# A change to a kernel

A Trainium2 kernel in raw Bass. Each change is traced through the code before it is run; then its result is given, and at the end why.

## The inputs

The reference program's inputs, by name, type and shape:

~~~text
L0_attn_x: float32 [8, 512, 128]
L0_attn_wq: float32 [128, 128]
L0_attn_bq: float32 [128]
L0_attn_wk: float32 [128, 128]
L0_attn_bk: float32 [128]
L0_attn_wv: float32 [128, 128]
L0_attn_bv: float32 [128]
L0_attn_wp: float32 [128, 128]
L0_attn_bp: float32 [128]
L0_ffn_weight: float32 [128, 128]
L0_ffn_bias: float32 [128]
~~~

## The kernel

This version passes the check below. Parts that the changes do not touch are left out, as marked.

~~~python
from contextlib import ExitStack
import numpy as np
import concourse.bass as bass
from concourse import mybir
F32 = mybir.dt.float32
F32R = mybir.dt.float32r
BF16 = mybir.dt.bfloat16
U32 = mybir.dt.uint32
ALU = mybir.AluOpType
ACT = mybir.ActivationFunctionType
X = mybir.AxisListType.X
P = 128
BLOCK = 32
# ... lines 14 to 16 left out
N_HEAD = 16
# ... lines 18 to 21 left out
def build_layer(nc, x, xT_in, proj_wT, ffn_w, bias_cols, bias_rows, tables, out):
    B, T, C = x.shape
    H, D = N_HEAD, C // N_HEAD
    NT = T // P
    NP = H // 2
    NG = H // 4
    SLOTS = 10
    NB = C // BLOCK
    VW = 32
# ... lines 31 to 33 left out
    with ExitStack() as ctx:
# ... lines 35 to 38 left out
        def sem(name):
            return ctx.enter_context(nc.semaphore(name))
# ... lines 41 to 60 left out
        ks = [sb(f"ks{i}", [P, NP, 2, T], F32R) for i in range(2)]
# ... lines 62 to 64 left out
        prob = [sb(f"prob{i}", [P, SLOTS, T]) for i in range(2)]
# ... lines 66 to 68 left out
        backT = sb("backT", [P, T])
# ... lines 70 to 73 left out
        rstd = sb("rstd", [P, 2, NT])
        nmr = sb("nmr", [P, 2, NT])
        x1 = sb("x1", [P, NT, P])
# ... lines 77 to 79 left out
        mxs = sb("mxs", [P, NT * NB])
        mxi = sb("mxi", [P, NT * NB])
        xq = sb("xq", [P, NT * NB, BLOCK])
        mag = sb("mag", [P, 2, NT * NB, BLOCK])
        rnd = sb("rnd", [P, 2, NT * NB, BLOCK])
        x2 = sb("x2", [P, NT, P])
# ... lines 86 to 91 left out
        ones_in = [sem(f"ones_in{i}") for i in range(2)]
# ... lines 93 to 100 left out
        cleared_stacks = sem("cleared_stacks")
        ones_set = sem("ones_set")
# ... lines 103 to 114 left out
        exp_full = sem("exp_full")
        exp_done = sem("exp_done")
# ... lines 117 to 125 left out
        nmr1_done = sem("nmr1_done")
        x1_done = sem("x1_done")
        amax_done = sem("amax_done")
        mxs_done = sem("mxs_done")
        mxi_done = sem("mxi_done")
        xq_done = sem("xq_done")
# ... lines 132 to 138 stand in the diff
        x1b_done = sem("x1b_done")
        st2_done = sem("st2_done")
        mv2_done = sem("mv2_done")
        vpe2_done = sem("vpe2_done")
        rstd2_done = sem("rstd2_done")
        nmr2_done = sem("nmr2_done")
        x2_done = sem("x2_done")
# ... lines 146 to 148 left out
        EXP_SCALE = float(np.float32(1.0 / np.sqrt(D)))
        N_FIRST, N_CONST = 4, 3
        PARTS_OUT = (16 * 3, 16 * 2)
        Q_STACKED, K_STACKED = 16 * 6, 16 * 4
        MISC = [((0, 1), "linear"), ((0, 3), "max"), ((0, 5), "q"), ((0, 7), "v"), ((0, 9), "y"),
# ... lines 154 to 169 stand in the diff
        FIRST_LOOPED, END_LOOPED = 2, B - 3
        def is_at(b, *ns):
            return isinstance(b, int) and b in ns
        def has_front(b):
            return not is_at(b, B - 2, B - 1)
        def misc_order(b):
# ... lines 176 to 182 stand in the diff
                if first and (what in BACK or what == "y" and g == 0):
                    if what == "y_back":
                        order.append(((g, k), "weights"))
                    continue
                order.append(((g, k), what))
            return order
        def place(what, g=None):
            return [at for at, w in MISC if w == what and g in (None, at[0])][0]
        class Use:
# ... lines 192 to 195 left out
            def filled(self, eng):
                eng.wait_ge(self.full, self.before + 1)
            def emptied(self, eng):
                eng.wait_ge(self.free, self.before + 1)
            def take(self, eng):
                if not (isinstance(self.before, int) and self.before == 0):
                    eng.wait_ge(self.free, self.before)
        BEFORE = {what: Use(i, (0, 0)) for i, what in enumerate(["q0", "k0", "v", "q1", "k1", "max"])}
        def uses_before(b):
            counts = [len(BEFORE)] + [len(misc_order(a)) for a in range(b)]
            return [sum((n + 1 - bank) // 2 for n in counts) for bank in range(2)]
        def misc_use(b, what, g=None):
            at = [place_at for place_at, _ in misc_order(b)].index(place(what, g))
            if isinstance(b, int):
                return Use(at, uses_before(b))
# ... lines 211 to 217 stand in the diff
            return max_ps[m % 3], m - before
        def head(g, c):
            return 2 * g + c // 2, c % 2
        def at_hand(eng, count):
# ... lines 222 to 224 left out
            eng.reg_mov(reg, count)
            return eng.snap(reg)
# ... lines 227 to 230 left out
        def send_max_rows(sp, b, g, use, par):
            use.emptied(sp)
            for s in range(2):
                sp.dma_start(qs[par][64 * s + 32:64 * s + 33, 2 * g:2 * g + 2, :].bitcast(F32),
                             maxrow[8 * s:8 * s + 8, g % 2, :].bitcast(F32)).then_inc(maxrow_in, 16)
        def load_residual(sp, b):
            if not (is_at(b, 0)):
                sp.wait_ge(mv1_done, b)
            sp.dma_start(x_res[:, :, :], x_tiles[b]).then_inc(res_loaded, 16)
        def write_parts(sp, f, which):
            dram = (q_dram, k_dram)[which]
            ready = at_hand(sp, 2 * f + 1 + which)
            if not is_at(f, 0):
                sp.wait_ge((q_stacked, k_stacked)[which], (Q_STACKED, K_STACKED)[which] * f)
            sp.wait_ge(lo_done, ready)
            for part, src in enumerate((part_hi[:, which, :].bitcast(F32), rot_b[:, which, :],
                                        part_hi[:, which, :].bitcast(F32))[:3 - which]):
                sp.dma_start(dram[part].rearrange("d h t -> (d h) t"), src).then_inc(parts_out[which], 16)
        def stack(sp, f, par, which):
            dram = (q_dram, k_dram)[which]
            arrived = at_hand(sp, PARTS_OUT[which] * (f + 1))
            if is_at(f, 0, 1):
                sp.wait_ge(cleared_stacks, 3 * (f + 1))
            elif which == 0:
                sp.wait_ge(exp_full, NG * SLOTS * (f - 1))
            sp.wait_ge(parts_out[which], arrived)
            for s in range(2):
                for r in range(2):
                    rows = slice(64 * s + 16 * r, 64 * s + 16 * r + 16)
                    part = r if which == 0 else 0
                    src = dram[part:part + 2, :, NP * s:NP * s + NP, :].rearrange("r d p t -> (r d) p t")
                    if which == 0:
                        sp.dma_start(qs[par][rows, :, :].bitcast(F32), src).then_inc(q_stacked, 16)
                    else:
                        sp.dma_start(ks[par][rows, :, s, :].bitcast(F32), src).then_inc(k_stacked, 16)
                if which == 0:
                    m = 64 * s + 32
                    sp.dma_start(qs[par][m:m + 1, :, :].bitcast(F32),
                                 ks[par][m + 8:m + 9, :, s, :].bitcast(F32)).then_inc(q_stacked, 16)
        def stack_ones(sp, par):
            sp.wait_ge(ones_set, 1)
            sp.wait_ge(cleared_stacks, 3 * (par + 1))
            for s in range(2):
                m = 64 * s + 32
                sp.dma_start(ks[par][m:m + 1, :, s, :].bitcast(F32), prob[0][0:NP, 0, :]).then_inc(ones_in[par], 16)
        def store(sp, b):
            sp.wait_ge(x2_done, b + 1)
            sp.dma_start(out_tiles[b], x2[:, :, :]).then_inc(stored, 16)
        @block.sync
        def _(sp):
            count_regs[0] = sp.alloc_register("count_at_hand")
            sp.dma_start(xT[0][:, :], xT_in[0]).then_inc(first_in, 16)
            sp.dma_start(wT[:, :, :], proj_wT).then_inc(first_in, 16)
            sp.dma_start(tab[:, 0:2 * T], tables[:, 0:2 * T]).then_inc(const_in, 16)
            sp.dma_start(xT[1][:, :], xT_in[1]).then_inc(x_loaded, 16)
            write_parts(sp, 0, 0)
            stack(sp, 0, 0, 0)
# ... lines 288 to 295 stand in the diff
                if not is_at(b, B - 1):
                    stack(sp, b + 1, 1 - par, 0)
                send_max_rows(sp, b, 1, misc_use(b, "max", 0), par)
                if not is_at(b, 0):
                    load_residual(sp, b - 1)
                if not is_at(b, B - 1):
                    stack(sp, b + 1, 1 - par, 1)
                send_max_rows(sp, b, 2, misc_use(b, "max", 1), par)
                if has_front(b):
                    write_parts(sp, b + 2, 0)
                if not is_at(b, 0, 1):
                    store(sp, b - 2)
                send_max_rows(sp, b, 3, misc_use(b, "max", 2), par)
                if has_front(b):
                    write_parts(sp, b + 2, 1)
                if not is_at(b, B - 1):
                    send_max_rows(sp, b + 1, 0, misc_use(b, "max", 3), 1 - par)
            body(0, 0)
            body(1, 1)
            with sp.Fori(FIRST_LOOPED, END_LOOPED, 2) as i:
                body(i, 0)
                body(i + 1, 1)
            body(B - 2, 0)
# ... lines 319 to 324 stand in the diff
            eng.wait_ge(sine_done, 2 * f + 1 + which)
            eng.tensor_tensor(rot_a[:, which, :], rot_a[:, which, :], rot_b[:, which, :], ALU.add)\
                .then_inc(rotated, 1)
        def split_lo(eng, f, which):
# ... lines 329 to 334 stand in the diff
                use.take(pe)
                for i in range(NT):
                    last = nc.tensor.transpose(use.ps[:, i * P:(i + 1) * P], src(i), ident)
                last.then_inc(use.full, 1)
            def project_front(f, use, w, par):
                if not is_at(f, 0):
# ... lines 341 to 344 left out
            def token_rows(use, source, weights):
                use.take(pe)
                for i in range(NT):
                    last = nc.tensor.matmul(use.ps[:, i * P:(i + 1) * P], source[:, i * P:(i + 1) * P],
                                            weights, start=True, stop=True)
                last.then_inc(use.full, 1)
            def score_unit(b, g, u, par):
                n = SLOTS * NG * b + SLOTS * g + u
                bank, ago = max_bank(g, u)
                if u == 0 and g == 0 and is_at(b, 1):
                    pe.wait_ge(ones_in[1], 16 * 2)
# ... lines 356 to 378 left out
            def softmax_bank(b, g, k, par):
                n = NG * SLOTS * b + SLOTS * g + k
                if k == 0:
                    pe.wait_ge(maxrow_in, 32 * (NG * b + g + 1))
# ... lines 383 to 390 left out
                for c, j, at in parts:
                    p, s = head(g, c)
                    last = nc.tensor.matmul(exp_ps[k % 2][:, at:at + T - j * P],
                                            ks[par][:, p, s, j * P:(j + 1) * P],
                                            qs[par][:, p, j * P:T], start=True, stop=True)
                last.then_inc(exp_full, 1)
            def value_part(b, g, j, par):
# ... lines 398 to 401 left out
                for c in range(4):
# ... lines 403 to 410 left out
                    last = nc.tensor.matmul(val_ps[32 * c:32 * c + VW, j * P:T],
                                            val[par][:, j, 4 * g + c, :], pr, start=j == 0, stop=j == 2,
                                            skip_group_check=True)
                if j == 2:
                    last.then_inc(val_full, 1)
            def turn_max(b, g, use):
                pe.wait_ge(max_done, SLOTS * (NG * b + g + 1))
# ... lines 418 to 420 left out
            def turn_y(b, g, use):
                pe.wait_ge(y_copied, NG * b + g + 1)
# ... lines 423 to 429 left out
            def turn_xd(b, use):
                pe.wait_ge(xd_done, b + 1)
                transposes(use, lambda i: rnd[:, 1, NB * i:NB * (i + 1), :].rearrange("p n c -> p (n c)"))
            def linear(use, turned):
                turned.emptied(pe)
                token_rows(use, backT, fwT[:, :])
# ... lines 436 to 447 left out
            pe.wait_ge(ones_in[0], 16 * 2)
# ... lines 449 to 453 left out
            def body(b, par):
                first = is_at(b, 0)
                order = dict(misc_order(b))
                for g in range(NG):
                    for k in range(SLOTS):
# ... lines 459 to 469 left out
                        what = order.get((g, k))
                        if what == "max":
                            turn_max(*((b, g + 1) if g < NG - 1 else (b + 1, 0)), misc_use(b, what, g))
                        if what == "y":
                            turn_y(*((b, g - 1) if g > 0 else (b - 1, NG - 1)), misc_use(b, what, g))
                        if what == "v":
                            token_rows(misc_use(b, "v"), xT[1 - par], wT[:, WV, :])
                        if what in ("q", "k"):
                            project_front(b + 2, misc_use(b, what), WQ if what == "q" else WK, par)
                        if what == "weights":
                            turn_weights(misc_use(b, "y_back"))
                        if what == "y_back":
                            turn_y_back(misc_use(b, "y_back"), misc_use(b, "y", 0))
                        if what == "project":
                            project_out(misc_use(b, "project"), misc_use(b, "y_back"))
                        if what == "xd":
                            turn_xd(b - 1, misc_use(b, "xd"))
                        if what == "linear":
                            linear(misc_use(b, "linear"), misc_use(b - 1, "xd"))
            body(0, 0)
            body(1, 1)
            with pe.Fori(FIRST_LOOPED, END_LOOPED, 2) as i:
                body(i, 0)
# ... lines 493 to 502 stand in the diff
            linear(TAIL["linear"], TAIL["xd"])
        @block.scalar
        def _(act):
            def copy_misc(use, dst, width=T):
                use.filled(act)
                nc.scalar.activation(dst, use.ps[:, 0:width], ACT.Copy).then_inc(use.free, 1)
            def swap(f, use, which):
                use.filled(act)
                if not is_at(f, 0):
                    act.wait_ge(parts_out[which], PARTS_OUT[which] * f)
                for to, at in ((0, 64), (64, 0)):
                    last = nc.scalar.activation(rot_b[to:to + 64, which, :], use.ps[at:at + 64, :], ACT.Copy)
                last.then_inc(swapped, 1)
# ... lines 516 to 518 left out
            def max_rows(b, g, use):
                n = NG * b + g
                use.filled(act)
                if not (is_at(b, 0) and g == 0):
                    act.wait_ge(maxrow_in, 32 * n)
                nc.scalar.activation(maxrow[:, g % 2, :], use.ps[0:16, 0:P], ACT.Copy).then_inc(use.free, 1)
            def exponentials(b, g, k):
                n = NG * SLOTS * b + SLOTS * g + k
                act.wait_ge(exp_full, n + 1)
                if k == 0 and not (is_at(b, 0) and g < 2):
                    act.wait_ge(val_full, NG * b + g - 1)
                nc.scalar.activation(prob[g % 2][:, k, :], exp_ps[k % 2][:, :], ACT.Exp,
                                     scale=EXP_SCALE).then_inc(exp_done, 1)
            def copy_y(b, g):
# ... lines 533 to 544 stand in the diff
            act.dma_start(brow[:, :, :], bias_rows).then_inc(const_in, 16)
            act.dma_start(fw[:, :, :], ffn_w.rearrange("o (n c) -> o n c", c=BLOCK)).then_inc(const_in, 16)
            swap(0, BEFORE["q0"], 0)
            swap(0, BEFORE["k0"], 1)
# ... lines 549 to 556 stand in the diff
            max_rows(0, 0, BEFORE["max"])
            def body(b, par):
                order = dict(misc_order(b))
                for g in range(NG):
                    for k in range(SLOTS):
                        exponentials(b, g, k)
                        if order.get((g, k)) == "max":
                            if g < NG - 1:
                                max_rows(b, g + 1, misc_use(b, "max", g))
                            else:
                                max_rows(b + 1, 0, misc_use(b, "max", g))
                        if k == 7 and not (is_at(b, 0) and g == 0):
                            copy_y(*((b, g - 1) if g > 0 else (b - 1, NG - 1)))
                        if has_front(b):
                            if (g, k) == ACT_AT["q_swap"]:
                                swap(b + 2, misc_use(b, "q"), 0)
                            if (g, k) == ACT_AT["k_swap"]:
                                swap(b + 2, misc_use(b, "k"), 1)
                            if (g, k) == ACT_AT["q_hi"]:
                                split_hi(b + 2, 0)
                            if (g, k) == ACT_AT["k_hi"]:
                                split_hi(b + 2, 1)
                        if is_at(b, 0):
                            if (g, k) == ACT_AT["y_back"]:
                                copy_misc(misc_use(b, "y_back"), fwT[:, :], P)
                        else:
# ... lines 583 to 593 stand in the diff
                body(i, 0)
                body(i + 1, 1)
# ... lines 596 to 609 stand in the diff
            ready_reg = dve.alloc_register("stats_ready")
            def rotate_cos(f, use, which):
                dve.wait_ge(swapped, 2 * f + 1 + which)
                w = 2 * which
                V.scalar_tensor_tensor(rot_a[:, which, :], use.ps[:, :], bcol[:, w:w + 1], cos,
                                       ALU.add, ALU.mult).then_inc(use.free, 1)
            def rotate_sin(f, which):
                dve.wait_ge(swapped, 2 * f + 1 + which)
                w = 2 * which + 1
                V.scalar_tensor_tensor(rot_b[:, which, :], rot_b[:, which, :], bcol[:, w:w + 1], sin,
                                       ALU.add, ALU.mult).then_inc(sine_done, 1)
            def set_values(f, use, par):
# ... lines 622 to 624 left out
                else:
                    dve.wait_ge(val_full, NG * (f - 1))
                bias = brow[:, 0, :].rearrange("p (a h d) -> p a h d", a=1, d=D).broadcast_to([P, NT, H, D])
                V.tensor_tensor(val[par][:, :, :, 0:D],
                                use.ps[:, :].rearrange("p (i h d) -> p i h d", i=NT, d=D), bias,
                                ALU.add).then_inc(use.free, 1)
            def row_maxima(b, g, u):
                dve.wait_ge(max_full, SLOTS * NG * b + SLOTS * g + u + 1)
# ... lines 633 to 646 left out
            def norm_y(b, g, use):
                use.filled(dve)
                src = use.ps[:, :].rearrange("p (i c w) -> p i c w", i=NT, w=VW)
                V.reciprocal(rden[:, :, :], src[:, :, :, D]).then_inc(rden_set, 1)
                dve.wait_ge(rden_set, NG * b + g + 1)
                r = rden[:, :, :].rearrange("p i (c a) -> p i c a", a=1).broadcast_to([P, NT, 4, D])
                V.tensor_tensor(y_tok[:, :, 4 * g:4 * g + 4, :], src[:, :, :, 0:D], r, ALU.mult)\
                    .then_inc(use.free, 1)
            def add_residual(b, use, h, other, other_ready):
                use.filled(dve)
                dve.wait_ge(other_ready, b + 1)
                if h is x2:
                    dve.wait_ge(stored, 16 * b + 1)
                V.tensor_tensor(h[:, :, :], use.ps[:, :].rearrange("p (i c) -> p i c", i=NT), other[:, :, :],
                                ALU.add).then_inc(use.free, 1)
            def row_stats(b, use, which, h, st_done):
                use.emptied(dve)
                for i in range(NT):
                    last = V.bn_stats(stats[:, which, i, :], h[:, i, :])
                last.then_inc(st_done, 1)
            def moments(b, which, st_done, mv_done):
                ready = b + 1
                if not isinstance(b, int):
                    dve.reg_mov(ready_reg, ready)
                    ready = dve.snap(ready_reg)
                dve.wait_ge(first_in, 16 * N_FIRST)
                dve.wait_ge(st_done, ready)
                for i in range(NT):
                    last = V.bn_aggr(mv[:, which, i, :], stats[:, which, i, :])
                last.then_inc(mv_done, 1)
            def shift(b, which, rstd_done, done):
# ... lines 678 to 683 stand in the diff
                                ALU.max, apply_absolute_value=True).then_inc(amax_done, 1)
                dve.wait_ge(amax_done, b + 1)
                V.tensor_scalar(mxs[:, :], amax[:, :], 1.0 / FP6_MAX, SCALE_FLOOR, ALU.mult, ALU.max)\
                    .then_inc(mxs_done, 1)
                dve.wait_ge(mxs_done, b + 1)
                V.reciprocal(mxi[:, :], mxs[:, :]).then_inc(mxi_done, 1)
            def binades(b):
                dve.wait_ge(xq_done, b + 1)
                V.tensor_scalar(mag[:, 1, :, :].bitcast(U32), xq[:, :, :].bitcast(U32), EXPONENT_BITS, None,
                                ALU.bitwise_and).then_inc(expo_done, 1)
            def magic(b):
                dve.wait_ge(expo_done, b + 1)
                V.tensor_scalar(mag[:, 0, :, :], mag[:, 1, :, :], 1.0, MAGIC, ALU.max, ALU.mult)
                V.tensor_scalar(mag[:, 1, :, :], mag[:, 1, :, :], 1.0, MAGIC_ODD, ALU.max, ALU.mult)\
                    .then_inc(mag_done, 1)
            def lower(b):
                dve.wait_ge(rnd_done, b + 1)
                V.tensor_tensor(rnd[:, 0, :, :], rnd[:, 0, :, :], rnd[:, 1, :, :], ALU.min)\
                    .then_inc(min_done, 1)
            def quantize_weights():
                amx, scl, inv = fw_s[:, 0, :], fw_s[:, 1, :], fw_s[:, 2, :]
                a, m, r, o = (fw_t[:, i, :, :] for i in range(4))
                def spread(v):
                    return v.rearrange("p (n a) -> p n a", a=1).broadcast_to([P, NB, BLOCK])
                def step(n, ins):
                    ins.then_inc(fw_step, 1)
                    dve.wait_ge(fw_step, n)
                step(1, V.tensor_reduce(amx, fw[:, :, :], X, ALU.max, apply_absolute_value=True))
                step(2, V.tensor_scalar(scl, amx, 1.0 / FP6_MAX, SCALE_FLOOR, ALU.mult, ALU.max))
                step(3, V.reciprocal(inv, scl))
                step(4, V.tensor_tensor(a, fw[:, :, :], spread(inv), ALU.mult))
                step(5, V.tensor_scalar(m.bitcast(U32), a.bitcast(U32), EXPONENT_BITS, None, ALU.bitwise_and))
                step(6, V.tensor_scalar(m, m, 1.0, None, ALU.max))
                step(7, V.scalar_tensor_tensor(r, m, MAGIC, a, ALU.mult, ALU.add))
                step(8, V.scalar_tensor_tensor(r, m, -MAGIC, r, ALU.mult, ALU.add))
                step(9, V.scalar_tensor_tensor(o, m, MAGIC_ODD, a, ALU.mult, ALU.add))
                step(10, V.scalar_tensor_tensor(o, m, -MAGIC_ODD, o, ALU.mult, ALU.add))
                step(11, V.tensor_tensor(o, o, r, ALU.min))
                step(12, V.tensor_tensor(o, o, spread(scl), ALU.mult))
            V.memset(ks[0][:, :, 0, :].bitcast(F32), 0.0).then_inc(cleared_stacks, 1)
            dve.wait_ge(first_in, 16 * N_FIRST)
            dve.wait_ge(const_in, 16 * N_CONST)
            for which, use in enumerate((BEFORE["q0"], BEFORE["k0"])):
                rotate_cos(0, use, which)
                rotate_sin(0, which)
                rotate_sum(dve, 0, which)
# ... lines 730 to 739 stand in the diff
                row_maxima(0, 1, u)
            def body(b, par):
                first, last = is_at(b, 0), is_at(b, B - 1)
                order = dict(misc_order(b))
                for g in range(NG):
                    for k in range(SLOTS):
                        if g < 2:
                            row_maxima(b, g + 2, k)
                        elif not last:
                            row_maxima(b + 1, g - 2, k)
                        what = order.get((g, k))
                        if what == "y":
                            norm_y(*((b, g - 1) if g > 0 else (b - 1, NG - 1)), misc_use(b, "y", g))
                        if has_front(b):
                            for which, name in enumerate("qk"):
                                if (g, k) == DVE_AT[name + "_cos"]:
                                    rotate_cos(b + 2, misc_use(b, name), which)
                                if (g, k) == DVE_AT[name + "_sin"]:
                                    rotate_sin(b + 2, which)
                        if what == "v":
                            set_values(b + 1, misc_use(b, "v"), 1 - par)
                        if what == "project":
                            add_residual(b - 1, misc_use(b, "project"), x1, x_res, xb_done)
                        if what == "linear":
                            add_residual(b - 2, misc_use(b, "linear"), x2, x1_bias, x1b_done)
                        if not first:
                            if (g, k) == DVE_AT["stats1"]:
                                row_stats(b - 1, misc_use(b, "project"), 0, x1, st1_done)
                            if (g, k) == DVE_AT["moments1"]:
                                moments(b - 1, 0, st1_done, mv1_done)
                            if (g, k) == DVE_AT["shift1"]:
                                shift(b - 1, 0, rstd1_done, nmr1_done)
# ... lines 772 to 775 left out
                            if (g, k) == DVE_AT["magic"]:
                                magic(b - 1)
                            if (g, k) == DVE_AT["lower"]:
                                lower(b - 1)
                        if not is_at(b, 0, 1):
                            if (g, k) == DVE_AT["stats2"]:
                                row_stats(b - 2, misc_use(b, "linear"), 1, x2, st2_done)
                            if (g, k) == DVE_AT["moments2"]:
                                moments(b - 2, 1, st2_done, mv2_done)
                            if (g, k) == DVE_AT["shift2"]:
                                shift(b - 2, 1, rstd2_done, nmr2_done)
            body(0, 0)
            body(1, 1)
            with dve.Fori(FIRST_LOOPED, END_LOOPED, 2) as i:
                body(i, 0)
# ... lines 791 to 813 stand in the diff
            ready_reg = gp.alloc_register("mask_ready")
            def mask(b, g, m):
                n = NG * SLOTS * b + SLOTS * g
                ready = n + 2 * m + 2
                if not isinstance(n, int):
                    gp.reg_mov(ready_reg, ready)
                    ready = gp.snap(ready_reg)
                gp.wait_ge(masks_cast, 3)
                gp.wait_ge(exp_done, ready)
                pr = prob[g % 2]
# ... lines 824 to 830 left out
                G.affine_select(out=at, in_=at, compare_op=ALU.is_ge, fill=0.0, base=0, pattern=pattern,
                                channel_multiplier=-1).then_inc(masked, 1)
            def bias_residual(b):
                gp.wait_ge(res_loaded, 16 * (b + 1))
                if not (is_at(b, 0)):
                    gp.wait_ge(mv1_done, b)
                bias = brow[:, 1, :].rearrange("p (a c) -> p a c", a=1).broadcast_to([P, NT, P])
                G.tensor_tensor(x_res[:, :, :], x_res[:, :, :], bias, ALU.add).then_inc(xb_done, 1)
            def deviation(b, which, ready, mid, done):
                gp.wait_ge(ready, b + 1)
# ... lines 841 to 851 stand in the diff
                    gp.wait_ge(mv2_done, b)
                bias = brow[:, 2, :].rearrange("p (a c) -> p a c", a=1).broadcast_to([P, NT, P])
                G.tensor_tensor(x1_bias[:, :, :], x1[:, :, :], bias, ALU.add).then_inc(x1b_done, 1)
            def round_add(b, odd):
# ... lines 856 to 868 stand in the diff
            G.memset(eps4[:, :], LN_EPS).then_inc(constants_set, 1)
            G.memset(half4[:, :], -0.5).then_inc(stored, 1)
            for v in val:
                last = G.memset(v[:, :, :, D:VW], 1.0)
            last.then_inc(constants_set, 1)
            gp.wait_ge(first_in, 16 * N_FIRST)
            G.tensor_copy(ident_bf[:, :], ident).then_inc(masks_cast, 1)
            for w in range(2):
                G.tensor_copy(causal_bf[:, w, :], causal).then_inc(masks_cast, 1)
            rotate_sum(gp, 1, 0)
            rotate_sum(gp, 1, 1)
            split_lo(gp, 1, 0)
            split_lo(gp, 1, 1)
            for h in range(2):
                G.memset(ks[1][:, :, h, :].bitcast(F32), 0.0).then_inc(cleared_stacks, 1)
            G.memset(qs[1][:, :, :].bitcast(F32), 0.0).then_inc(cleared_stacks, 1)
            def body(b, par):
                for g in range(NG):
                    for k in range(SLOTS):
                        if k % 2 == 1:
                            mask(b, g, k // 2)
                        if has_front(b):
                            if (g, k) == POOL_AT["q_sum"]:
                                rotate_sum(gp, b + 2, 0)
                            if (g, k) == POOL_AT["k_sum"]:
                                rotate_sum(gp, b + 2, 1)
                            if (g, k) == POOL_AT["q_lo"]:
                                split_lo(gp, b + 2, 0)
                            if (g, k) == POOL_AT["k_lo"]:
                                split_lo(gp, b + 2, 1)
                        if not is_at(b, 0):
                            if (g, k) == POOL_AT["bias1"]:
                                bias_residual(b - 1)
# ... lines 902 to 908 stand in the diff
                                round_add(b - 1, 1)
                            if (g, k) == POOL_AT["sub_even"]:
                                round_sub(b - 1, 0)
# ... lines 912 to 918 stand in the diff
                            deviation(b - 2, 1, mv2_done, vpe2_done, rstd2_done)
            body(0, 0)
            body(1, 1)
            with gp.Fori(FIRST_LOOPED, END_LOOPED, 2) as i:
                body(i, 0)
# ... lines 924 to 938 stand in the diff
    D = C // N_HEAD
    half = D // 2
    i = np.arange(half, dtype=np.float32)
    theta = (np.float32(1.0) / np.power(np.float32(10000.0), np.float32(2.0) * i / np.float32(D))).astype(np.float32)
# ... lines 943 to 945 left out
    d2, odd = p % (C // 2) // N_HEAD, p // (C // 2)
    cos = c[:, d2].T
    sin = s[:, d2].T * np.where(odd == 0, -1.0, 1.0).astype(np.float32)[:, None]
# ... lines 949 to 951 left out
def kernel(L0_attn_x, L0_attn_wq, L0_attn_bq, L0_attn_wk, L0_attn_bk, L0_attn_wv, L0_attn_bv, L0_attn_wp,
# ... lines 953 to 956 left out
    B, T, C = x.shape
    D = C // N_HEAD
# ... lines 959 to 978 left out
~~~

## The check

Each version is built for the chip and then run in the instruction-level simulator with its race detector on. The run must end, and the outputs must be finite and agree with the reference within bounds. A version can fail by a data race, a semaphore race, a deadlock, NaN or inf, wrong values, a read of memory that it has not written, or a refusal by the build. The simulator fills memory that was never written with NaN and refuses most reads of bytes that still belong to an earlier tile.

## Change 1, to the kernel above

~~~diff
--- before.py
+++ after.py
@@ -132,7 +132,7 @@
         expo_done = sem("expo_done")
         mag_done = sem("mag_done")
         add_done = sem("add_done")
-        even_done = sem("even_done")
+        tail_step = sem("tail_step")
         rnd_done = sem("rnd_done")
         min_done = sem("min_done")
         xd_done = sem("xd_done")
@@ -154,16 +154,16 @@
                 ((1, 1), "y_back"), ((1, 3), "max"), ((1, 5), "project"), ((1, 7), "k"), ((1, 9), "y"),
                 ((2, 3), "max"), ((2, 9), "y"),
                 ((3, 3), "max"), ((3, 8), "xd"), ((3, 9), "y")]
-        ACT_AT = {"q_swap": (0, 5), "k_swap": (1, 7), "y_back": (1, 1), "q_hi": (1, 4), "k_hi": (2, 5),
+        ACT_AT = {"q_swap": (0, 5), "k_swap": (1, 7), "y_back": (1, 1), "q_hi": (1, 4), "k_hi": (2, 4),
                   "xd": (3, 8), "norm1": [(2, 0), (2, 1), (2, 2), (2, 3)],
                   "norm2": [(0, 8), (0, 9), (1, 0), (1, 2)]}
         DVE_AT = {"stats2": (0, 3), "moments2": (0, 4), "q_cos": (0, 6), "q_sin": (0, 7),
                   "shift2": (0, 8), "stats1": (1, 6), "moments1": (1, 7), "k_cos": (1, 8),
                   "k_sin": (2, 1), "shift1": (2, 0), "block_scales": (2, 4), "binades": (2, 6),
-                  "magic": (2, 8), "lower": (3, 3)}
+                  "magic": (2, 7), "lower": (3, 3)}
         POOL_AT = {"deviation2": (0, 6), "q_sum": (1, 0), "bias1": (1, 2), "q_lo": (1, 6),
-                   "deviation1": (1, 8), "k_sum": (2, 2), "over_scales": (2, 4), "k_lo": (2, 6),
-                   "add_even": (2, 8), "add_odd": (2, 9), "sub_even": (3, 0), "sub_odd": (3, 2),
+                   "deviation1": (1, 8), "k_sum": (2, 2), "over_scales": (2, 4), "k_lo": (2, 4),
+                   "add_even": (2, 7), "add_odd": (2, 8), "sub_even": (2, 9), "sub_odd": (3, 1),
                    "dequantize": (3, 4), "bias2": (3, 6)}
         FRONT = ["q", "k"]
         BACK = ["y_back", "project", "xd", "linear"]
@@ -176,7 +176,7 @@
             first, last = is_at(b, 0), is_at(b, B - 1)
             order = []
             for (g, k), what in MISC:
-                if what in FRONT and not has_front(b) or last and (what == "v" or what == "max" and g == NG - 1):
+                if what in FRONT and not has_front(b) or last and (what in ("v", "xd") or what == "max" and g == NG - 1):
                     continue
                 if what == "linear" and is_at(b, 1):
                     continue
@@ -211,7 +211,7 @@
             looped = uses_before(FIRST_LOOPED)
             return Use(at, [looped[bank] + (b - FIRST_LOOPED) * ((len(MISC) + 1 - bank) // 2) for bank in range(2)])
         TAIL = {what: Use(i, uses_before(B))
-                for i, what in enumerate(["linear_before", "y", "y_back", "project", "xd", "linear"])}
+                for i, what in enumerate(["xd_before", "y", "linear_before", "y_back", "project", "xd", "linear"])}
         def max_bank(g, u):
             m = SLOTS * (g % 2) + u
             before = [j for j in range(m - 2 * SLOTS, m) if (j % (2 * SLOTS)) % 3 == m % 3][-1]
@@ -288,8 +288,8 @@
             stack_ones(sp, 0)
             write_parts(sp, 1, 0)
             write_parts(sp, 1, 1)
+            send_max_rows(sp, 0, 0, BEFORE["max"], 0)
             stack_ones(sp, 1)
-            send_max_rows(sp, 0, 0, BEFORE["max"], 0)
             def body(b, par):
                 if has_front(b):
                     load_x(sp, b + 2, par, BEFORE["v"] if is_at(b, 0) else misc_use(b - 1, "v"))
@@ -319,6 +319,7 @@
             body(B - 1, 1)
             load_residual(sp, B - 1)
             store(sp, B - 2)
+            sp.wait_ge(tail_step, 4)
             store(sp, B - 1)
             sp.wait_ge(stored, 16 * B + 1)
         def rotate_sum(eng, f, which):
@@ -329,6 +330,15 @@
             eng.wait_ge(hi_done, 2 * f + 1 + which)
             eng.tensor_tensor(rot_b[:, which, :], rot_a[:, which, :], part_hi[:, which, :].bitcast(F32),
                               ALU.subtract).then_inc(lo_done, 1)
+        def over_scales(eng, b):
+            eng.wait_ge(mxi_done, b + 1)
+            inv = mxi[:, :].rearrange("p (n a) -> p n a", a=1).broadcast_to([P, NT * NB, BLOCK])
+            eng.tensor_tensor(xq[:, :, :], x1[:, :, :].rearrange("p i (n c) -> p (i n) c", c=BLOCK), inv,
+                            ALU.mult).then_inc(xq_done, 1)
+        def dequantize(eng, b):
+            eng.wait_ge(min_done, b + 1)
+            s = mxs[:, :].rearrange("p (n a) -> p n a", a=1).broadcast_to([P, NT * NB, BLOCK])
+            eng.tensor_tensor(rnd[:, 1, :, :], rnd[:, 0, :, :], s, ALU.mult).then_inc(xd_done, 1)
         @block.tensor
         def _(pe):
             def transposes(use, src):
@@ -493,10 +503,11 @@
                 body(i + 1, 1)
             body(B - 2, 0)
             body(B - 1, 1)
-            linear(TAIL["linear_before"], misc_use(B - 1, "xd"))
             for j in (0, 1, 3, 2):
                 value_part(B - 1, NG - 1, j, 1)
+            turn_xd(B - 2, TAIL["xd_before"])
             turn_y(B - 1, NG - 1, TAIL["y"])
+            linear(TAIL["linear_before"], TAIL["xd_before"])
             turn_y_back(TAIL["y_back"], TAIL["y"])
             project_out(TAIL["project"], TAIL["y_back"])
             turn_xd(B - 1, TAIL["xd"])
@@ -533,12 +544,12 @@
                 n = NG * b + g
                 act.wait_ge(val_full, n + 1)
                 nc.scalar.activation(y_raw[:, g % 2, :], val_ps[:, :], ACT.Copy).then_inc(y_copied, 1)
-            def norm(b, which, h, i, ready, done):
-                if i == 0:
-                    act.wait_ge(ready, b + 1)
-                one = nc.scalar.activation(h[:, i, :], h[:, i, :], ACT.Identity,
-                                           bias=nmr[:, which, i:i + 1], scale=rstd[:, which, i:i + 1])
-                if i == NT - 1:
+            def norm(b, which, h, tiles, ready, done, last=True):
+                act.wait_ge(ready, b + 1)
+                for i in tiles:
+                    one = nc.scalar.activation(h[:, i, :], h[:, i, :], ACT.Identity,
+                                               bias=nmr[:, which, i:i + 1], scale=rstd[:, which, i:i + 1])
+                if last:
                     one.then_inc(done, 1)
             act.dma_start(tab[:, 2 * T:], tables[:, 2 * T:]).then_inc(first_in, 16)
             act.dma_start(bcol[:, :], bias_cols).then_inc(first_in, 16)
@@ -549,8 +560,8 @@
             split_hi(0, 0)
             split_hi(0, 1)
             write_parts(act, 0, 1)
+            swap(1, BEFORE["q1"], 0)
             stack(act, 0, 0, 1)
-            swap(1, BEFORE["q1"], 0)
             swap(1, BEFORE["k1"], 1)
             split_hi(1, 0)
             split_hi(1, 1)
@@ -583,11 +594,13 @@
                             if (g, k) == ACT_AT["y_back"]:
                                 copy_misc(misc_use(b, "y_back"), backT[:, :])
                             if (g, k) in ACT_AT["norm1"]:
-                                norm(b - 1, 0, x1, ACT_AT["norm1"].index((g, k)), nmr1_done, x1_done)
-                            if (g, k) == ACT_AT["xd"]:
+                                i = ACT_AT["norm1"].index((g, k))
+                                norm(b - 1, 0, x1, [i], nmr1_done, x1_done, i == NT - 1)
+                            if (g, k) == ACT_AT["xd"] and not is_at(b, B - 1):
                                 copy_misc(misc_use(b, "xd"), backT[:, :])
                         if not is_at(b, 0, 1) and (g, k) in ACT_AT["norm2"]:
-                            norm(b - 2, 1, x2, ACT_AT["norm2"].index((g, k)), nmr2_done, x2_done)
+                            i = ACT_AT["norm2"].index((g, k))
+                            norm(b - 2, 1, x2, [i], nmr2_done, x2_done, i == NT - 1)
             body(0, 0)
             body(1, 1)
             with act.Fori(FIRST_LOOPED, END_LOOPED, 2) as i:
@@ -596,14 +609,12 @@
             body(B - 2, 0)
             body(B - 1, 1)
             copy_y(B - 1, NG - 1)
-            for i in range(NT):
-                norm(B - 2, 1, x2, i, nmr2_done, x2_done)
+            copy_misc(TAIL["xd_before"], backT[:, :])
             copy_misc(TAIL["y_back"], backT[:, :])
-            for i in range(NT):
-                norm(B - 1, 0, x1, i, nmr1_done, x1_done)
+            norm(B - 1, 0, x1, (0, 1), nmr1_done, x1_done)
+            norm(B - 2, 1, x2, range(NT), nmr2_done, x2_done)
             copy_misc(TAIL["xd"], backT[:, :])
-            for i in range(NT):
-                norm(B - 1, 1, x2, i, nmr2_done, x2_done)
+            norm(B - 1, 1, x2, (0, 1), nmr2_done, x2_done)
         @block.vector
         def _(dve):
             V = nc.vector
@@ -678,6 +689,11 @@
                 dve.wait_ge(rstd_done, b + 1)
                 V.scalar_tensor_tensor(nmr[:, which, :], mv[:, which, :, 0], -1.0, rstd[:, which, :],
                                        ALU.mult, ALU.mult).then_inc(done, 1)
+            def norm_rest(which, h):
+                for i in (2, 3):
+                    last = V.tensor_scalar(h[:, i, :], h[:, i, :], rstd[:, which, i:i + 1],
+                                           nmr[:, which, i:i + 1], ALU.mult, ALU.add)
+                last.then_inc(tail_step, 1)
             def block_scales(b):
                 dve.wait_ge(x1_done, b + 1)
                 V.tensor_reduce(amax[:, :], x1[:, :, :].rearrange("p i (n c) -> p (i n) c", c=BLOCK), X,
@@ -730,10 +746,10 @@
             split_lo(dve, 0, 0)
             split_lo(dve, 0, 1)
             set_values(0, BEFORE["v"], 0)
+            quantize_weights()
             for which, use in enumerate((BEFORE["q1"], BEFORE["k1"])):
                 rotate_cos(1, use, which)
                 rotate_sin(1, which)
-            quantize_weights()
             for u in range(SLOTS):
                 row_maxima(0, 0, u)
             for u in range(SLOTS):
@@ -791,23 +807,34 @@
                 body(i + 1, 1)
             body(B - 2, 0)
             body(B - 1, 1)
+            norm_y(B - 1, NG - 1, TAIL["y"])
             add_residual(B - 2, TAIL["linear_before"], x2, x1_bias, x1b_done)
-            row_stats(B - 2, TAIL["linear_before"], 1, x2, st2_done)
-            moments(B - 2, 1, st2_done, mv2_done)
-            shift(B - 2, 1, rstd2_done, nmr2_done)
-            norm_y(B - 1, NG - 1, TAIL["y"])
             add_residual(B - 1, TAIL["project"], x1, x_res, xb_done)
             row_stats(B - 1, TAIL["project"], 0, x1, st1_done)
             moments(B - 1, 0, st1_done, mv1_done)
+            row_stats(B - 2, TAIL["linear_before"], 1, x2, st2_done)
+            moments(B - 2, 1, st2_done, mv2_done)
             shift(B - 1, 0, rstd1_done, nmr1_done)
+            dve.wait_ge(nmr1_done, B)
+            norm_rest(0, x1)
+            shift(B - 2, 1, rstd2_done, nmr2_done)
+            dve.wait_ge(tail_step, 1)
             block_scales(B - 1)
+            over_scales(dve, B - 1)
             binades(B - 1)
             magic(B - 1)
+            V.tensor_tensor(rnd[:, 0, :, :], xq[:, :, :], mag[:, 0, :, :], ALU.add).then_inc(tail_step, 1)
+            dve.wait_ge(tail_step, 2)
+            V.tensor_tensor(rnd[:, 0, :, :], rnd[:, 0, :, :], mag[:, 0, :, :], ALU.subtract).then_inc(tail_step, 1)
+            dve.wait_ge(tail_step, 3)
             lower(B - 1)
+            dequantize(dve, B - 1)
             add_residual(B - 1, TAIL["linear"], x2, x1_bias, x1b_done)
             row_stats(B - 1, TAIL["linear"], 1, x2, st2_done)
             moments(B - 1, 1, st2_done, mv2_done)
             shift(B - 1, 1, rstd2_done, nmr2_done)
+            dve.wait_ge(nmr2_done, B)
+            norm_rest(1, x2)
         @block.gpsimd
         def _(gp):
             G = nc.gpsimd
@@ -841,11 +868,6 @@
                 G.tensor_tensor(vpe[:, which, :], mv[:, which, :, 1], eps4[:, :], ALU.add).then_inc(mid, 1)
                 gp.wait_ge(mid, b + 1)
                 G.tensor_tensor(rstd[:, which, :], vpe[:, which, :], half4[:, :], ALU.pow).then_inc(done, 1)
-            def over_scales(b):
-                gp.wait_ge(mxi_done, b + 1)
-                inv = mxi[:, :].rearrange("p (n a) -> p n a", a=1).broadcast_to([P, NT * NB, BLOCK])
-                G.tensor_tensor(xq[:, :, :], x1[:, :, :].rearrange("p i (n c) -> p (i n) c", c=BLOCK), inv,
-                                ALU.mult).then_inc(xq_done, 1)
             def bias_x1(b):
                 gp.wait_ge(x1_done, b + 1)
                 if not (is_at(b, 0)):
@@ -856,13 +878,10 @@
                 gp.wait_ge(mag_done, b + 1)
                 G.tensor_tensor(rnd[:, odd, :, :], xq[:, :, :], mag[:, odd, :, :], ALU.add).then_inc(add_done, 1)
             def round_sub(b, odd):
-                gp.wait_ge(add_done, 2 * b + 1 + odd)
-                G.tensor_tensor(rnd[:, odd, :, :], rnd[:, odd, :, :], mag[:, odd, :, :], ALU.subtract)\
-                    .then_inc(rnd_done if odd else even_done, 1)
-            def dequantize(b):
-                gp.wait_ge(min_done, b + 1)
-                s = mxs[:, :].rearrange("p (n a) -> p n a", a=1).broadcast_to([P, NT * NB, BLOCK])
-                G.tensor_tensor(rnd[:, 1, :, :], rnd[:, 0, :, :], s, ALU.mult).then_inc(xd_done, 1)
+                gp.wait_ge(add_done, 2 * b + 1 + (odd if not is_at(b, B - 1) else 0))
+                less = G.tensor_tensor(rnd[:, odd, :, :], rnd[:, odd, :, :], mag[:, odd, :, :], ALU.subtract)
+                if odd:
+                    less.then_inc(rnd_done, 1)
             G.memset(qs[0][:, :, :].bitcast(F32), 0.0).then_inc(cleared_stacks, 1)
             G.memset(ks[0][:, :, 1, :].bitcast(F32), 0.0).then_inc(cleared_stacks, 1)
             G.memset(prob[0][0:NP, 0, :], 1.0).then_inc(ones_set, 1)
@@ -902,7 +921,7 @@
                             if (g, k) == POOL_AT["deviation1"]:
                                 deviation(b - 1, 0, mv1_done, vpe1_done, rstd1_done)
                             if (g, k) == POOL_AT["over_scales"]:
-                                over_scales(b - 1)
+                                over_scales(gp, b - 1)
                             if (g, k) == POOL_AT["add_even"]:
                                 round_add(b - 1, 0)
                             if (g, k) == POOL_AT["add_odd"]:
@@ -912,7 +931,7 @@
                             if (g, k) == POOL_AT["sub_odd"]:
                                 round_sub(b - 1, 1)
                             if (g, k) == POOL_AT["dequantize"]:
-                                dequantize(b - 1)
+                                dequantize(gp, b - 1)
                             if (g, k) == POOL_AT["bias2"]:
                                 bias_x1(b - 1)
                         if not is_at(b, 0, 1) and (g, k) == POOL_AT["deviation2"]:
@@ -924,15 +943,11 @@
                 body(i + 1, 1)
             body(B - 2, 0)
             body(B - 1, 1)
-            deviation(B - 2, 1, mv2_done, vpe2_done, rstd2_done)
             bias_residual(B - 1)
             deviation(B - 1, 0, mv1_done, vpe1_done, rstd1_done)
-            over_scales(B - 1)
-            round_add(B - 1, 0)
+            deviation(B - 2, 1, mv2_done, vpe2_done, rstd2_done)
             round_add(B - 1, 1)
-            round_sub(B - 1, 0)
             round_sub(B - 1, 1)
-            dequantize(B - 1)
             bias_x1(B - 1)
             deviation(B - 1, 1, mv2_done, vpe2_done, rstd2_done)
 def constants(T, C):
~~~

### Trace

1. Hunks in order.
- Semaphores: `even_done` goes and `tail_step` comes.
- Slot tables: k_hi moves to (2,4), magic (2,7), k_lo (2,4), add_even (2,7), add_odd (2,8), sub_even (2,9), sub_odd (3,1).
- `misc_order`: the last block drops "xd". `TAIL` becomes xd_before, y, linear_before, y_back, project, xd, linear over two PSUM banks.
- SP prologue: `send_max_rows(sp, 0, 0, ...)` now precedes `stack_ones(sp, 1)` (qs[0], ks[1], prob[0]).
- SP tail: waits `tail_step` 4 before the last store.
- `over_scales` and `dequantize` take an engine argument.
- PE tail: turn_xd(B-2) is added and linear_before moves after turn_y.
- ACT: `norm` takes a list of tiles, swap(1, q1) precedes stack(0,0,1), and the tail is reordered.
- DVE: `norm_rest` is new, quantize_weights moves earlier, and the tail gains over_scales, an even-half add and subtract, and dequantize.
- Pool: `round_sub` signals only for odd, with a changed tail wait. The tail shrinks.

2. PSUM uses at the tail. Banks alternate: xd_before, linear_before, project and linear are on bank 0; y, y_back and xd are on bank 1. `uses_before(B)` counts with `misc_order`, so dropping "xd" in block B-1 is counted. ACT skips its copy by `not is_at(b, B - 1)`, and PE finds no "xd" in its order. The body's linear at B-1 uses misc_use(B-2, "xd"), which still exists. Counts agree.

3. Can the tail deadlock? PE's turn_xd(B-2) needs xd_done B-1, from Pool's body. turn_y needs ACT copy_y, issued before ACT's xd_before copy. linear_before needs that copy. DVE runs norm_y, linear_before, then project; project needs y_back, which needs norm_y and ACT's copy. Pool's bias_residual(B-1) needs the residual load, which needs mv1_done B-1 from the body. DVE makes both moments before shift(B-1), and Pool's two deviations wait on those. No cycle.

4. backT has three tail writers. ACT's xd_before copy follows the fill by turn_xd, behind the body's project on PE. The y_back copy waits for turn_y_back, which PE issues after linear_before. The xd copy waits for turn_xd(B-1), after project. Matmuls complete in program order, so earlier reads are past.

5. Split norm. ACT writes x1 tiles 0 and 1, DVE tiles 2 and 3. `block_scales(B - 1)` has x1_done B and tail_step 1. Pool's bias_x1 itself waits x1_done B and mv2_done B-1, neither of which covers tiles 2 and 3, but its preceding round_add waits mag_done B, which DVE raises after `dve.wait_ge(tail_step, 1)`. tail_step runs 1 (x1), 2 (add), 3 (subtract), 4 (x2), and SP's last store waits both x2_done B and 4. Covered.

6. Tail reuse of xq, mxi, mxs, rnd. Pool's last reads for B-2 precede its deviation(B-1, 0), and DVE waits rstd1_done B in shift before rewriting. rnd[:,1] is read by PE turn_xd(B-2); Pool overwrites it after mag_done B, which DVE raises after linear_before was filled. The changes of incrementing engine on xq_done and xd_done (B-1 to B) have the same order.

7. Pool counts. add_done enters the tail at 2(B-1); one round_add gives 2B-1. round_sub waits 2(B-1)+1+0 = 2B-1. Exact. `even_done` has no waiter in the printed lines.

8. DVE even half. `magic` writes mag[:,0] without an increment, then mag[:,1] with mag_done. The next instruction is `V.tensor_tensor(rnd[:, 0, :, :], xq[:, :, :], mag[:, 0, :, :], ALU.add)`. Is mag[:,0] waited for? xq is, through xq_done in binades. For mag_done, DVE has no wait. The Trainium skill's VectorE page says the per-op DRAIN does not make a same-engine read after write safe, and that a semaphore or one intervening op removes the stale read. One op intervenes here, the write of mag[:,1], so the measured silicon case is avoided. Nothing explicit orders the pair for a detector, while every neighbouring read after write has a wait (`wait_ge(tail_step, 2)` for instance). This remains a possible race.

9. Body slots. At (2,4) Pool's k_lo waits hi_done from ACT (2,4), which needs k_sum from Pool (2,2). Pool's over_scales needs mxi from DVE (2,4), needing ACT norm at (2,3). DVE binades (2,6) needs xq; adds at (2,7) and (2,8) need magic (2,7). lower (3,3) needs sub_odd (3,1). All point backward.

10. ACT prologue. swap(1, q1) waits for q1 before stack(0,0,1) loads ks[0]. q1's bank needs k0 freed by DVE, which needs no stack. Whether PE projects q1 before its first scores is in omitted lines, so no verdict rests there. Moving quantize_weights adds only DVE delay before q1 is freed.

11. SP prologue. `stack_ones` reads DRAM-like source rows from SBUF: `prob[0][0:NP, 0, :]`, slot 0 of prob[0], set to 1.0 by Pool. Who next writes those bytes? ACT in exponentials(0,0,0): `nc.scalar.activation(prob[g % 2][:, k, :], ...)` with g=0, k=0. Its wait is `exp_full` ≥ 1; the val_full wait is skipped for b=0, g<2. exp_full comes from softmax_bank(0,0,0), which waits `maxrow_in` ≥ 32.
Before the change, the two ones DMAs for par 1 were issued ahead of the maxrow DMAs, so maxrow_in 32 at least came behind them in SP's stream. Now the maxrow DMAs go first, and SP then waits cleared_stacks 6 and issues the ones DMAs. maxrow_in can reach 32 with the ones DMAs not yet issued.

12. Does another line close step 11? `ones_in[1]` is waited by PE at `u == 0 and g == 0 and is_at(b, 1)`, a score of block 1, which DVE consumes at body 0 from g=2 on: after the group 0 exponentials. ones_in[0] at 16*2 covers only par 0. ACT's whole prologue has no ones_in wait, and max_rows waits only its PSUM fill. cleared_stacks is waited by SP, after the maxrow send. Parts of softmax_bank and of PE's prologue are omitted, but an earlier ones_in[1] wait there would make the printed one for b=1 redundant. So ACT's write of exp values to prob[0] slot 0 and the DMA read of it are unordered. If the write wins, ks[1]'s ones rows hold exponentials.

13. Correction to step 12's wording on ranking: even if the DMAs happen to read early enough in time, the pair has no ordering edge, so a detector can report it on any schedule. The values may stay right.

14. Weighing: the tail counts, banks and waits hold. The prologue swap leaves the ones read of prob[0] against ACT's first exponential unordered, met early in block 0. The mag[:,0] read in the tail is a second, weaker and later candidate of the same kind. The forecast is a data race on prob[0] slot 0.

Verdict before the run: it fails with a data race (chance of passing: 17 in 100).

### Result

The version failed with a data race.

~~~text
RaceCondition: Single-core race (core 0)
WRITE(prob0) without proper synchronization with prior op READ(prob0) that updates ones_in1 to 16, but this WRITE only waited on ones_in1 >= 0. The prior op is SDMA packets on HWDGE queue of SP (qSPDynamicHW) engines 0,1,2,3,4,5,6,7 (#22 on engine 0).
Prior Instruction I-86 :  SP DMACopy wait:S[cleared_stacks]>=6 out=[dt.float32@ks1_set+262144:[[8192, 1], [1024, 8], [1, 512]]] in=[dt.float32@prob0_set:[[5120, 8], [1, 1], [1, 512]]] queue=qSPDynamicHW mode=Copy oob_is_err=True cce_op=AluOpType.bypass single_packet=False ant_dge_precooked=False  update:S[ones_in1]+=16
Current Instruction I-3383 : ACT Activation wait:S[exp_full]>=1 out=[dt.float32@prob0_set:[[5120, 128], [1, 512]]] in=[dt.float32@exp_ps0_set:[[512, 128], [1, 512]], 0, 0.3535533845424652, 0] func=ActivationFunctionType.Exp  update:S[exp_done]++1
~~~

## Trying a fix

Steps 11 and 12 found it: I-86 is a `stack_ones(sp, 1)` read of `prob0`, I-3383 the first exponential, which waits only `exp_full` 1. ACT must wait for 32 on `ones_in[1]`, after `max_rows`, which SP needs first. Step 8's `mag` read also gets its missing wait.

~~~diff
--- before.py
+++ after.py
@@ -567,4 +567,5 @@
             split_hi(1, 1)
             max_rows(0, 0, BEFORE["max"])
+            act.wait_ge(ones_in[1], 16 * 2)
             def body(b, par):
                 order = dict(misc_order(b))
@@ -824,4 +825,5 @@
             binades(B - 1)
             magic(B - 1)
+            dve.wait_ge(mag_done, B)
             V.tensor_tensor(rnd[:, 0, :, :], xq[:, :, :], mag[:, 0, :, :], ALU.add).then_inc(tail_step, 1)
             dve.wait_ge(tail_step, 2)
~~~

Both ones DMAs add 16, so 32 means both reads of `prob[0]` ended before any exponential. SP reaches them once `max_rows` has freed its bank, and Pool's clears need only ACT work issued earlier, so no cycle is likely. `magic(B - 1)` brings `mag_done` to B, which DVE can then meet. The remaining risk is a tail fault that the early stop hid, or one in left-out lines. Chance of passing: 82 in 100.

The patched version failed with a data race.

~~~text
RaceCondition: Single-core race (core 0)
WRITE(rden) without proper synchronization with prior op READ(rden) which is DVE instruction #743, but this WRITE is only synchronized with DVE instructions through #742.
Prior Instruction I-5694 : DVE TensorTensor wait:S[rden_set]>=30 out=[dt.float32@y_tok_set+32:[[512, 128], [128, 4], [1, 32]]] in=[dt.float32@misc0_set:[[512, 128], [32, 16], [1, 8]], dt.float32@rden_set:[[16, 128], [1, 16], [0, 8]]] op=AluOpType.mult  update:S[misc_free0]++1
Current Instruction I-5698 : DVE Reciprocal wait:S[misc_full1]>=54 out=[dt.float32@rden_set:[[16, 128], [1, 16]]] in=[dt.float32@misc1_set+8:[[512, 128], [32, 16]]]  update:S[rden_set]++1
~~~

### A second try, on top of the first

The first fault is gone; a second one that it hid now shows. I-5694 is the multiply of `norm_y(B - 1, 1)` at slot (2, 9): `rden_set` 30 and `y_tok` offset 32 fit B = 8, g = 1. I-5698 is the reciprocal of `norm_y(B - 1, 2)` at (3, 9). It overwrites `rden` with DVE synchronized only through #742, not the reader #743. The last block's order used to put "xd" between these two "y" uses, at indices 8, 9, 10, so both had bank 0 and the second fill waited for the multiply's release. Dropping "xd" moves the second to index 9, bank 1, without that edge. DVE must wait for the first use's release. Other blocks keep "xd", and the tail's "y" shares bank 1 with (3, 9).

~~~diff
--- before.py
+++ after.py
@@ -767,4 +767,6 @@
                         what = order.get((g, k))
                         if what == "y":
+                            if last and g == NG - 1:
+                                misc_use(b, "y", g - 1).emptied(dve)
                             norm_y(*((b, g - 1) if g > 0 else (b - 1, NG - 1)), misc_use(b, "y", g))
                         if has_front(b):
~~~

`emptied` waits for the `misc_free0` increment of the earlier multiply itself, so its read of `rden` has ended before the reciprocal writes. The next increment there comes from ACT's copy of `xd_before`, whose fill first takes the bank after the counted one, so no semaphore race should follow. The wait looks only at earlier DVE work and adds no cycle. The remaining risk is another tail hazard not yet reached by the detector. Chance of passing: 80 in 100.

The patched version passed the check.

The run confirms that, with both patches applied, the check finds no race; the version was not run on a chip. The waits order the reuses of `prob[0]` and `rden` that the messages name, so they remove both reported faults, and the early max-row send stays. The second pair lies in DVE's own in-order queue, with the minimum of `lower(B - 2)` between; no run shows whether a chip would meet that fault. The first try's sentence that Pool's clears "need only ACT work issued earlier" leaves out DVE: `rotate_sum(gp, 1, 0)` ahead of them waits `sine_done`, which DVE raises before any row maximum, so this makes no cycle either. The `mag_done` wait was tested by no run alone. "Other blocks keep "xd"" is false: block 0 drops it but keeps the (3, 3) "max", so its "y" uses at (2, 9) and (3, 9) share bank 0.

## Why change 1 failed

An overwrite must follow the completion of the read. This rests on the message and on the Trainium skill's overview, where engines synchronise only through semaphores.

Before the change, the ones copies stood ahead of the max-row copies on SP's queue. Within one ring a later packet's write comes after an earlier packet's read, and the first exponential follows the max-row copies through PE. The check accepted that order. Nothing is ordered across engines, so it covers only rings that both DMAs use, and it is not established for every row on a chip. On a chip the swapped order could let exponentials enter the ones rows of `ks[1]` (not run).

The second fault has the same rule inside one engine: between DVE's read of `rden` in I-5694 and its rewrite in I-5698 the check asks for a chain of waits, directly or through another engine, or an explicit drain, and does not count the order of DVE's queue. Before the change a PSUM bank shared by both "y" uses supplied the wait by the way. Removing a use from a list that assigns banks in turn can also remove such edges, even when every count still agrees.

The trace in hindsight. The forecast was right. Step 11 decided it, and step 12 found no wait that covers the parity 1 copies. Step 12 rested partly on left-out lines of `softmax_bank` and of PE's prologue; the first message settles that doubt. Step 2 checked that the bank counts agree, and they do, but no step asked what the change of bank inside the last block takes away. It took away the order on `rden`, which the second run showed once the first race was gone. Step 14's "the tail counts, banks and waits hold" speaks of the tail and does not cover that body. Step 2 also rests on the left-out body of `Use`, and step 10 leaves PE's prologue order open. Step 8's second candidate, the read of `mag[:, 0, :, :]` with one op between, is named by no message. The patched version orders it with `dve.wait_ge(mag_done, B)`; whether the checker would have objected without that wait was not run.

To carry over. When two DMA sends on one queue swap places, list what each one reads, and find what orders the next writer of those source bytes after that read. For a compute engine and DMAs on SP's queue this is a chain of waits from the DMA's completion or, as before the change here, from the completion of a later DMA of that queue on the same rings. For a later DMA the order of a ring can serve, but only where both packets are on that ring. When a use leaves a rotation of banks, recount the bank of each later use, and find what now orders the scratch buffers that the old bank waits protected.
